# A change to a kernel

A Trainium2 kernel in raw Bass. Each change is traced through the code before it is run; then its result is given, and at the end why.

## The inputs

From the reference program:

~~~python
kernel_name = 'mk_xattn_ffn_d1_seqx_r4_8d5bec'
~~~

The reference program's inputs, by name, type and shape:

~~~text
x: float32 [64, 128, 256]
ctx_768: float32 [64, 128, 192]
L0_xattn_Wq: float32 [256, 1024]
L0_xattn_Wk: float32 [192, 1024]
L0_xattn_Wv: float32 [192, 1024]
L0_xattn_Wo: float32 [1024, 256]
L0_xattn_bo: float32 [256]
L0_xattn_q_down: float32 [256, 32]
L0_xattn_q_up: float32 [32, 1024]
L0_xattn_q_alpha: float32 [1]
L0_xattn_k_down: float32 [192, 32]
L0_xattn_k_up: float32 [32, 1024]
L0_xattn_k_alpha: float32 [1]
L0_xattn_v_down: float32 [192, 32]
L0_xattn_v_up: float32 [32, 1024]
L0_xattn_v_alpha: float32 [1]
L0_xattn_o_down: float32 [1024, 32]
L0_xattn_o_up: float32 [32, 256]
L0_xattn_o_alpha: float32 [1]
L0_xattn_Wk_ipa: float32 [192, 1024]
L0_xattn_Wv_ipa: float32 [192, 1024]
L0_ffn_w1: float32 [1024, 256]
L0_ffn_conv_w: float32 [1024, 1, 3]
L0_ffn_conv_b: float32 [1024]
L0_ffn_w2: float32 [256, 1024]
~~~

## The kernel

This version passes the check below. Parts that the changes do not touch are left out, as marked.

~~~python
from contextlib import ExitStack
import concourse.bass as bass
from concourse import mybir
F32 = mybir.dt.float32
F32R = mybir.dt.float32r
BF16 = mybir.dt.bfloat16
ALU = mybir.AluOpType
ACT = mybir.ActivationFunctionType
AX = mybir.AxisListType
P = 128
SEQS, TOK, DM = 64, 128, 256
CD = 192
HEADS, DH = 16, 64
ID = HEADS * DH
RANK = 32
IPA = 4
ORG = TOK - IPA
HID = 1024
NB = 4
GROUPS = SEQS // NB
T = NB * TOK
PAIRS = HEADS // 2
QUADS = HEADS // 4
CHUNKS = QUADS * NB
HALVES = 2 * CHUNKS
CT = HID // P
LN_EPS = 1e-5
CLIP = 1e-5
MAGIC = 12582912.0
UNITS = 2 + 6 * QUADS
U_Q, U_K, U_V = (0, 3), (1, 4), (2, 5)
N_STATS, N_VAR, N_POW, N_NORM = 0, 2, 3, 5
N_XT = 8
N_CSPLIT = 8
# ... lines 35 to 40 stand in the diff
M_QT, M_BC1 = 12, 13
M_F1 = 14
M_TILE = (0, 1, 3, 4, 6, 7, 9, 10)
M_HMAX = M_F1 + M_TILE[-1] + 4
# ... lines 45 to 47 left out
Q2_DVE = len(range(0, CT, 3))
FINISH_HALVES = M_F2[1] + 2
class At:
    def __init__(self, off, reg=None, lo=None, hi=None):
        self.off, self.reg = off, reg
        self.lo, self.hi = (off, off) if reg is None else (lo, hi)
    def shift(self, k):
        return At(self.off + k, self.reg, self.lo + k, self.hi + k)
    def exists(self, first=0):
        return self.lo >= first and self.hi < GROUPS
    def count(self, per, k):
        return per * self.off + k if self.reg is None else self.reg * per + (per * self.off + k)
# ... lines 60 to 65 left out
def need(eng, sem, value):
    if isinstance(value, int) and value <= 0:
        return
    eng.wait_ge(sem, value)
# ... lines 70 to 79 left out
def program(nc, x, ctxT, cipaT, Wq, Wk, Wv, Wo, bo, q_downT, q_up, k_downT, k_up, v_downT, v_up, o_downT, o_up,
            alphas, Wk_ipa, Wv_ipa, w1T, conv_w, conv_b, w2T, out):
    with ExitStack() as ctx:
        def sb(name, shape, dt=F32):
            return ctx.enter_context(nc.sbuf_tensor(name, shape, dt))
        def sem(name):
            return ctx.enter_context(nc.semaphore(name))
        WQ = [sb(f"WQ{i}", [P, 2, ID], F32R) for i in "hl"]
# ... lines 88 to 92 left out
        W1 = sb("W1", [P, 2, HID], BF16)
        W2 = sb("W2", [P, CT, DM], BF16)
        BO = sb("BO", [P, DM])
        CW = sb("CW", [P, CT, 3])
        CB = sb("CB", [P, CT])
        WD = sb("WD", [P, 2])
        IDF = sb("IDF", [P, P])
        IDB = sb("IDB", [P, P], BF16)
        ONES = sb("ONES", [P, P])
# ... lines 102 to 109 left out
        QM = sb("QM", [P, PAIRS, 2, T])
# ... lines 111 to 119 left out
        X2 = sb("X2", [P, NB, DM])
        Q1T = sb("Q1T", [P, 2, T], BF16)
        BC = sb("BC", [P, T])
        GBS = sb("GBS", [P, 4, NB, TOK])
        GB = [GBS[:, i] for i in range(4)]
        H = sb("H", [P, CT, T])
        BS = [sb(f"BS{i}", [P, NB, 6]) for i in range(2)]
# ... lines 127 to 133 left out
        SMALL = sb("SMALL", [P, 8])
# ... lines 135 to 140 left out
        PS = ctx.enter_context(nc.psum_tensor("PS", [P, 8, 512], F32))
# ... lines 142 to 146 left out
        psF = PS[:, 7, :]
        consts, factors_zero, ident = sem("consts"), sem("factors_zero"), sem("ident")
        small_in = sem("small_in")
        w_in = [sem(f"w_in{i}") for i in range(5)]
        du_full, du_used = sem("du_full"), sem("du_used")
        wsum, wsum_all, wscale = sem("wsum"), sem("wsum_all"), sem("wscale")
        w_high, w_low = sem("w_high"), sem("w_low")
        wq_steps = sem("wq_steps")
        kv_full, kv_used, ipa_out = sem("kv_full"), sem("kv_used"), sem("ipa_out")
        zeroed = sem("zeroed")
# ... lines 157 to 162 left out
        c_split = sem("c_split")
# ... lines 164 to 181 left out
        f2_full, fin_done = sem("f2_full"), sem("fin_done")
        out_done = sem("out_done")
        vipa_dram = nc.dram_tensor("v_ipa_rows", [SEQS * IPA, ID], F32, kind="Internal").ap()
        kipa_dram = nc.dram_tensor("k_ipa_columns", [GROUPS, P, PAIRS * NB * IPA], F32, kind="Internal").ap()
# ... lines 186 to 205 stand in the diff
                du.append((q_dn_t, k, q_up_t, c, wq_raw[:, k, 512 * c:512 * c + 512], 0))
        for k, (a, b) in enumerate(((wk_raw, wv_raw), (wkr_raw, wvr_raw))):
            for c in range(2):
                du.append((k_dn_t, k, k_up_t, c, a[:, 512 * c:512 * c + 512], 1))
                du.append((v_dn_t, k, v_up_t, c, b[:, 512 * c:512 * c + 512], 2))
        DU_O = len(du)
        DU_N = DU_O + 4
        splits = [(wq_raw[:, k, :], WQ[0][:, k, :], WQ[1][:, k, :], DH ** -0.5) for k in range(2)]
        splits += [(wk_raw, WK[0][:], WK[1][:], 1.0), (wv_raw, WV[0][:], WV[1][:], 1.0),
                   (wkr_raw, WKR[0][:], WKR[1][:], 1.0), (wvr_raw, WVR[0][:], WVR[1][:], 1.0)]
        splits += [(wo_raw[:, 4 * k:4 * k + 4, :], WO[0][:, 4 * k:4 * k + 4, :], WO[1][:, 4 * k:4 * k + 4, :], 1.0) for k in range(2)]
        du_of_split = [2, 4, 7, 8, 11, 12, 14, 16]
# ... lines 218 to 249 stand in the diff
            def project(g, n):
                if n == 0:
                    need(sp, unit_full, g.count(UNITS, 2 - UNITS))
                    sp.dma_start(XIN[:], seqs(x, g)).then_inc(x_in, 16)
                    need(sp, c_split, g.count(2, 0))
                    i = g.off if g.reg is None else g.reg + g.off
                    sp.dma_start(CRAW[:], ctxT[i][0:P, :]).then_inc(c_in, 16)
                    sp.dma_start(RRAW[0:64, :], ctxT[i][P:CD, :]).then_inc(c_in, 16)
                    sp.dma_start(RRAW[64:128, :], ctxT[i][P:CD, :]).then_inc(c_in, 16)
                if n == N_KI:
                    need(sp, kipa_in, g.count(QUADS, 0))
                    i = g.off if g.reg is None else g.reg + g.off
                    sp.dma_start(KI[:].rearrange("p k n -> p (k n)"), kipa_dram[i]).then_inc(ki_in, 16)
                q = quad_at(n - N_K[0])
                if q is not None:
                    need(sp, o_full, g.count(CHUNKS, 4 * q + NB - CHUNKS))
                    rows_of = vipa_dram.rearrange("(g b j) n -> g j b n", b=NB, j=IPA)
                    i = g.off if g.reg is None else g.reg + g.off
                    sp.dma_start(V[ORG:TOK, :, 256 * q:256 * q + 256],
                                 rows_of[i][:, :, 256 * q:256 * q + 256]).then_inc(vipa_in[q], 16)
            def attend(g, n):
                if n == 12 and g.exists():
                    need(sp, x2_done, g.count(2, 0))
                    sp.dma_start(XRES[:], seqs(x, g)).then_inc(xres_in, 16)
            def finish(g, n):
# ... lines 275 to 281 stand in the diff
                if g.exists():
                    project(g, n + HALVES)
                if g.shift(1).exists(1):
                    project(g.shift(1), n)
                if g.shift(-2).exists():
                    finish(g.shift(-2), n + HALVES)
                if g.shift(-1).exists():
                    finish(g.shift(-1), n)
            run_groups(sp, steps)
            sp.wait_ge(out_done, 16 * GROUPS)
# ... lines 292 to 322 stand in the diff
            def project(g, n):
                if n == N_XT:
                    pe.wait_ge(ln1_done, g.count(1, 1))
                    for k in range(2):
                        bank = unit(g, k)
                        for b in range(NB):
                            m = pe.transpose(bank[:, TOK * b:TOK * b + TOK], XIN[:, b, P * k:P * k + P], IDF[:])
                        m.then_inc(unit_full, 1)
                for a in range(2):
                    q = quad_at(n - N_Q[a])
                    if q is not None:
# ... lines 334 to 336 left out
                        bank = unit(g, 2 + 6 * q + U_Q[a])
# ... lines 338 to 342 left out
                    if q is not None:
                        tile = slice(P * (2 * q + a), P * (2 * q + a) + P)
                        pe.wait_ge(c_split, g.count(2, 2))
                        bank = unit(g, 2 + 6 * q + U_K[a])
# ... lines 347 to 351 left out
                    if q is not None:
                        bank = unit(g, 2 + 6 * q + U_V[a])
# ... lines 354 to 411 left out
            def finish(g, n):
                if n == M_QT:
                    pe.wait_ge(q1_done, g.count(1, 1))
                    need(pe, fin_done, g.count(2, 0))
                    bank = psF.bitcast(BF16).rearrange("p (k b t) -> p k b t", k=2, b=NB)
# ... lines 417 to 420 left out
                if n == M_BC1:
                    pe.wait_ge(diag_done, g.count(2, 1))
                    pe.wait_ge(q1t_done, g.count(1, 1))
                    mm(psF, ONES[:], DIAG.rearrange("p b t -> p (b t)"), start=True, stop=True).then_inc(bc_full, 1)
                j = tile_at(n - M_F1)
                if 0 <= j < CT:
                    if j == 0:
                        pe.wait_ge(bc_done, g.count(2, 1))
                    else:
                        pe.wait_ge(g_done, g.count(CT, j))
# ... lines 431 to 438 left out
                if n == M_BC2:
                    pe.wait_ge(diag_done, g.count(2, 2))
                    mm(psF, ONES[:], DIAG.rearrange("p b t -> p (b t)"), start=True, stop=True).then_inc(bc_full, 1)
                for c in range(2):
                    if n == M_F2[c]:
                        if c == 0:
                            pe.wait_ge(q2_done, g.count(CT, CT))
                        else:
                            pe.wait_ge(fin_done, g.count(2, 1))
                        for b in range(2):
                            tok = slice(TOK * (2 * c + b), TOK * (2 * c + b) + TOK)
# ... lines 450 to 467 stand in the diff
                    project(g.shift(1), n)
                if g.shift(-2).exists():
                    finish(g.shift(-2), n + HALVES)
                if g.shift(-1).exists():
                    finish(g.shift(-1), n)
# ... lines 473 to 489 stand in the diff
                    need(act, unit_full, g.count(UNITS, 0))
                    act.activation(CTH[0][:], CRAW[:], ACT.Identity)
                    act.activation(CTR[:], RRAW[:], ACT.Identity).then_inc(c_high, 1)
                if n == N_XT:
                    for k in range(2):
                        act.wait_ge(unit_full, g.count(UNITS, k + 1))
                        act.activation(XT[0][:, k, :], psU[k], ACT.Identity).then_inc(xt_high, 1)
                for a in range(2):
                    q = quad_at(n - N_Q[a] - 1)
                    if q is not None:
                        u = 2 + 6 * q + U_Q[a]
                        act.wait_ge(unit_full, g.count(UNITS, u + 1))
                        act.activation(QM[0:64, 2 * q + a, 0, :], psU[u % 2][0:64, :], ACT.Identity)
                        act.activation(QM[64:128, 2 * q + a, 1, :], psU[u % 2][64:128, :], ACT.Identity).then_inc(unit_free[u % 2], 1)
                    q = quad_at(n - N_K[a] - 1)
                    if q is not None:
                        u = 2 + 6 * q + U_K[a]
                        act.wait_ge(unit_full, g.count(UNITS, u + 1))
                        act.activation(KT[:, 2 * q + a, :, 0:ORG], psU[u % 2].rearrange("p (b t) -> p b t", b=NB)[:, :, 0:ORG],
                                       ACT.Identity).then_inc(unit_free[u % 2], 1)
                q = quad_at(n - N_V[1] - 1)
                if q is not None:
                    u = 2 + 6 * q + U_V[1]
                    act.wait_ge(unit_full, g.count(UNITS, u + 1))
                    act.activation(V[0:ORG, 2:4, 256 * q:256 * q + 256],
                                   psU[u % 2][0:ORG, :].rearrange("p (b n) -> p b n", b=2), ACT.Identity).then_inc(unit_free[u % 2], 1)
            def attend(g, n, half_of):
                s = n // 2
                gc, c = chunk_at(g, s - 2)
                if half_of == "pt" and gc.exists():
                    act.wait_ge(t_full, gc.count(CHUNKS, c + 1))
                    act.activation(PT[:], psT, ACT.Identity).then_inc(pt_done, 1)
                gc, c = chunk_at(g, s - 3)
                if half_of == "ot" and gc.exists():
                    act.wait_ge(o_full, gc.count(CHUNKS, c + 1))
                    act.activation(OT[0][c % 2][:], psO, ACT.Identity).then_inc(ot_high, 1)
# ... lines 526 to 531 left out
            def finish(g, n):
                if n == M_QT + 1:
                    act.wait_ge(q1t_full, g.count(1, 1))
                    act.activation(Q1T[:].rearrange("p k t -> p (k t)"), psF.bitcast(BF16), ACT.Identity).then_inc(q1t_done, 1)
                for c, m in enumerate((M_BC1 + 1, M_BC2 + 1)):
                    if n == m:
# ... lines 538 to 540 left out
                        else:
                            act.wait_ge(g_done, g.count(CT, CT))
                        act.activation(BC[:], psF, ACT.Identity).then_inc(bc_done, 1)
                j = tile_at(n - M_F1 - 1)
                if 0 <= j < CT:
                    act.wait_ge(g_done, g.count(CT, j + 1))
                    if j < NB:
                        need(act, out_done, g.count(16, 0))
                    act.activation(H[:, j, :].rearrange("p (b t) -> p b t", b=NB), GB[j % 4], ACT.Identity,
                                   bias=CB[:, j:j + 1], scale=CW[:, j, 1:2]).then_inc(t1_done, 1)
                j = tile_at(n - M_F1 - 3)
                if 0 <= j < CT:
# ... lines 553 to 561 stand in the diff
                if n % 2 == 0:
                    attend(g, n, "pt")
                    attend(g, n, "ot")
                if g.exists():
                    project(g, n + HALVES)
                if g.shift(1).exists(1):
                    project(g.shift(1), n)
                if g.shift(-2).exists():
                    finish(g.shift(-2), n + HALVES)
                if g.shift(-1).exists():
                    finish(g.shift(-1), n)
                if n % 2 == 0:
                    attend(g, n, "exp")
# ... lines 575 to 634 stand in the diff
                for b in range(NB):
                    m = dve.bn_aggr(MV[i][:, b, :], BS[i][:, b, :])
                m.then_inc(mv_sem, 1)
                dve.wait_ge(mv_sem, g.count(1, 1))
                dve.tensor_scalar(VE[i][:], MV[i][:, :, 1], LN_EPS, None, ALU.add).then_inc(var_sem, 1)
            def normalise(i, dst, src):
                for b in range(NB):
                    m = dve.tensor_scalar(dst[:, b, :], src[:, b, :], MV[i][:, b, 0:1], RS[i][:, b:b + 1],
                                          ALU.subtract, ALU.mult)
                return m
            def scales(g, i, clip, levels, worth):
                step = lambda k: dve.wait_ge(quant[i], g.count(4, k))
# ... lines 647 to 650 left out
                dve.reciprocal(AR[i][:], AM[i][:]).then_inc(quant[i], 1)
                step(3)
                dve.tensor_scalar(AS[i][:], AR[i][:], levels, None, ALU.mult).then_inc(quant[i], 1)
# ... lines 654 to 657 left out
            def project(g, n):
                if n in (N_STATS, N_STATS + 1):
                    if n == N_STATS:
                        dve.wait_ge(x_in, g.count(16, 16))
                    for b in range(2 * (n - N_STATS), 2 * (n - N_STATS) + 2):
                        m = dve.bn_stats(BS[0][:, b, :], XIN[:, b, :])
                    if n == N_STATS + 1:
                        m.then_inc(ln1_stats, 1)
                if n == N_VAR:
                    variance(g, 0, ln1_stats, ln1_mv, ln1_var)
                if n == N_NORM:
                    dve.wait_ge(ln1_rstd, g.count(1, 1))
                    normalise(0, XIN, XIN).then_inc(ln1_done, 1)
                if n == N_CSPLIT:
                    dve.wait_ge(c_high, g.count(1, 1))
                    dve.tensor_tensor(CTR[64:128, :], RRAW[64:128, :], CTR[64:128, :].bitcast(F32), ALU.subtract).then_inc(c_split, 1)
                if n == N_XT + 1:
                    for k in range(2):
                        dve.wait_ge(xt_high, g.count(2, k + 1))
                        dve.tensor_tensor(XT[1][:, k, :], psU[k], XT[0][:, k, :].bitcast(F32), ALU.subtract).then_inc(unit_free[k], 1)
                q = quad_at(n - N_V[0] - 1)
                if q is not None:
                    u = 2 + 6 * q + U_V[0]
                    dve.wait_ge(unit_full, g.count(UNITS, u + 1))
                    dve.tensor_copy(V[0:ORG, 0:2, 256 * q:256 * q + 256],
                                    psU[u % 2][0:ORG, :].rearrange("p (b n) -> p b n", b=2)).then_inc(unit_free[u % 2], 1)
            def attend_low(g, s):
                gc, c = chunk_at(g, s - 3)
                if gc.exists():
                    dve.wait_ge(ot_high, gc.count(CHUNKS, c + 1))
                    dve.tensor_tensor(OT[1][c % 2][:], psO, OT[0][c % 2][:].bitcast(F32), ALU.subtract).then_inc(ot_done, 1)
            def attend(g, s):
                gc, c = chunk_at(g, s - 1)
                if g.exists():
                    dve.wait_ge(s_full, g.count(CHUNKS, s + 1))
                    dve.tensor_reduce(MX[s % 2][:, 4:8], psS[:, :, ORG:TOK], AX.X, ALU.max, negate=True).then_inc(max_done, 1)
                    dve.tensor_reduce(MX[s % 2][:, 0:4], psS[:, :, 0:ORG], AX.X, ALU.max, negate=True)
                if gc.exists():
                    dve.wait_ge(exp_done, gc.count(CHUNKS, c + 1))
                    dve.tensor_reduce(SU[c % 2][:, 4:8], SM[c % 2][:, :, ORG:TOK], AX.X, ALU.add).then_inc(sum_done, 1)
                if g.exists():
                    dve.wait_ge(max_done, g.count(CHUNKS, s + 1))
                    dve.tensor_tensor(SM[s % 2][:, :, ORG:TOK], psS[:, :, ORG:TOK],
                                      MX[s % 2][:, 4:8].unsqueeze(2).broadcast_to([P, 4, IPA]), ALU.add).then_inc(sub_done, 1)
                if gc.exists():
                    dve.wait_ge(sum_done, gc.count(CHUNKS, c + 1))
                    dve.reciprocal(RC[c % 2][:], SU[c % 2][:]).then_inc(rec_done, 1)
            def finish(g, n):
# ... lines 706 to 712 left out
                for c in range(2):
                    if n == M_X2[c]:
# ... lines 715 to 717 left out
                        dve.tensor_tensor(X2[:, 2 * c:2 * c + 2, :], psY[c], XRES[:, 2 * c:2 * c + 2, :], ALU.add).then_inc(x2_done, 1)
# ... lines 719 to 724 left out
                if n == M_NORM:
                    dve.wait_ge(ln2_rstd, g.count(1, 1))
                    normalise(1, XN2, X2).then_inc(ln2_done, 1)
                    dve.wait_ge(ln2_done, g.count(1, 1))
                    dve.tensor_reduce(AR[0][:], XN2, AX.X, ALU.max, apply_absolute_value=True).then_inc(quant[0], 1)
                if n == M_NORM + 1:
# ... lines 731 to 736 left out
                    dve.tensor_scalar(Q1, XN2, MAGIC, None, ALU.subtract).then_inc(q1_done, 1)
                j = tile_at(n - M_F1 - 2)
                if 0 <= j < CT:
                    dve.wait_ge(t2_done, g.count(CT, j + 1))
                    y = H[:, j, :].rearrange("p (b t) -> p b t", b=NB)
                    dve.scalar_tensor_tensor(out=y[:, :, 0:TOK - 1], in0=GB[j % 4][:, :, 1:TOK], scalar=CW[:, j, 2:3],
                                              in1=y[:, :, 0:TOK - 1], op0=ALU.mult, op1=ALU.add).then_inc(t3_done, 1)
                j = tile_at(n - M_F1 - 1)
                if 0 <= j < CT:
                    dve.wait_ge(t1_done, g.count(CT, j + 1))
                    y = H[:, j, :].rearrange("p (b t) -> p b t", b=NB)
                    dve.scalar_tensor_tensor(out=y[:, :, 1:TOK], in0=GB[j % 4][:, :, 0:TOK - 1], scalar=CW[:, j, 0:1],
                                             in1=y[:, :, 1:TOK], op0=ALU.mult, op1=ALU.add).then_inc(t2_done, 1)
                j = tile_at(n - M_F1)
                if 0 <= j < CT:
                    dve.wait_ge(f1_full, g.count(CT, j + 1))
                    if j == 0:
                        dve.wait_ge(bc_done, g.count(2, 1))
                    if j >= 4:
                        dve.wait_ge(h_done, g.count(CT, j - 3))
                    dve.tensor_tensor(GB[j % 4].rearrange("p b t -> p (b t)"), psF, BC[:], ALU.mult).then_inc(g_done, 1)
                j = tile_at(n - M_F1 - 3)
                if 0 <= j < CT:
                    dve.wait_ge(th_done, g.count(CT, j + 1))
                    y = H[:, j, :].rearrange("p (b t) -> p b t", b=NB)
                    dve.scalar_tensor_tensor(out=y, in0=GB[j % 4], scalar=1.0, in1=y, op0=ALU.add, op1=ALU.mult).then_inc(h_done, 1)
                if n in (M_HMAX, M_HMAX + 1):
                    if n == M_HMAX:
                        dve.wait_ge(h_done, g.count(CT, CT))
                    for b in range(2 * (n - M_HMAX), 2 * (n - M_HMAX) + 2):
                        dve.tensor_reduce(HM[:, b, :], H[:, :, TOK * b:TOK * b + TOK].rearrange("p j t -> p t j"), AX.X, ALU.max,
                                          apply_absolute_value=True).then_inc(hm_done, 1)
                if n == M_HT:
                    dve.wait_ge(ht_full, g.count(1, 1))
                    dve.tensor_reduce(AR[1][:], psF.rearrange("p (b c) -> p b c", b=NB), AX.X, ALU.max).then_inc(quant[1], 1)
                    scales(g, 1, 2 * CLIP, 127.0, 1.0 / 254.0)
                for j in range(0, CT, 3):
                    if n == M_Q2 + j // 3:
                        dve.wait_ge(bc_done, g.count(2, 2))
                        if j >= 4:
                            dve.wait_ge(q2_done, g.count(CT, j - 3))
                        dve.tensor_tensor(GB[j % 4].rearrange("p b t -> p (b t)"), H[:, j, :], BC[:], ALU.mult).then_inc(q2_scaled[0], 1)
                for j in range(CT):
                    if n == M_Q2 + j // 3:
                        if j % 3 == 0:
                            dve.wait_ge(q2_scaled[0], g.count(Q2_DVE, j // 3 + 1))
                        else:
# ... lines 784 to 795 stand in the diff
                    project(g, n + HALVES)
                if g.shift(1).exists(1):
                    project(g.shift(1), n)
                if g.shift(-1).exists():
                    finish(g.shift(-1), n)
# ... lines 801 to 806 stand in the diff
                               pattern=[[-1, P]], channel_multiplier=1).then_inc(ident, 1)
            pool.wait_ge(ident, 2)
            pool.tensor_copy(IDB[:], IDF[:]).then_inc(ident, 1)
            pool.wait_ge(consts, 1)
            def carrier(g, i):
                if g.reg is not None:
                    pool.tensor_tensor(IDLE[1][:, i:i + 1], HALF[:, 0:1], HALF[:, 0:1], ALU.add)
            def project(g, n):
                if n == N_POW:
                    pool.wait_ge(ln1_var, g.count(1, 1))
                    pool.tensor_tensor(RS[0][:], VE[0][:], HALF[:], ALU.pow).then_inc(ln1_rstd, 1)
                if n == N_CSPLIT:
                    pool.wait_ge(c_high, g.count(1, 1))
                    pool.tensor_tensor(CTH[1][:], CRAW[:], CTH[0][:].bitcast(F32), ALU.subtract).then_inc(c_split, 1)
                q = quad_at(n - N_V[0])
                if q is not None:
                    pool.wait_ge(ki_in, g.count(16, 16))
                    need(pool, s_full, g.count(CHUNKS, 4 * q + NB - CHUNKS))
                    carrier(g, q)
                    for a in range(2 * q, 2 * q + 2):
                        m = pool.tensor_copy(KT[:, a, :, ORG:TOK], KI[:, a, :].rearrange("p (b j) -> p b j", b=NB))
                    m.then_inc(kipa_in, 1)
            def attend(g, n):
                s, half = divmod(n, 2)
                gc, c = chunk_at(g, s - 1)
                if half == 0 and gc.exists():
                    pool.wait_ge(rec_done, gc.count(CHUNKS, c + 1))
                    for i, part in enumerate((SM[c % 2][:, :, 0:ORG], SM[c % 2][:, :, ORG:TOK])):
                        shape = [P, 4, (ORG, IPA)[i]]
                        m = pool.tensor_tensor(part, part, RC[c % 2][:, 4 * i:4 * i + 4].unsqueeze(2).broadcast_to(shape), ALU.mult)
                    m.then_inc(p_done, 1)
            def finish(g, n):
                if n == M_POW:
                    pool.wait_ge(ln2_var, g.count(1, 1))
                    pool.tensor_tensor(RS[1][:], VE[1][:], HALF[:], ALU.pow).then_inc(ln2_rstd, 1)
                for j in range(CT):
                    if n == M_Q2 + j // 3 and j % 3:
                        pool.wait_ge(bc_done, g.count(2, 2))
# ... lines 845 to 855 stand in the diff
                    b = (n - 16) // 2
                    pool.wait_ge(xres_in, g.count(16, 16))
                    pool.tensor_tensor(XRES[:, b, :], XRES[:, b, :], BO[:], ALU.add).then_inc(xres_done, 1)
            def steps(g, n):
                if g.exists():
                    project(g, n + HALVES)
                if g.shift(-2).exists():
                    finish(g.shift(-2), n + HALVES)
# ... lines 864 to 898 left out
~~~

## The check

Each version is built for the chip and then run in the instruction-level simulator with its race detector on. The run must end, and the outputs must be finite and agree with the reference within bounds. A version can fail by a data race, a semaphore race, a deadlock, NaN or inf, wrong values, a read of memory that it has not written, or a refusal by the build. The simulator fills memory that was never written with NaN and refuses most reads of bytes that still belong to an earlier tile.

## Change 1, to the kernel above

~~~diff
--- before.py
+++ after.py
@@ -35,6 +35,9 @@
 N_KI = 6
 N_Q, N_K, N_V = (10, 14), (11, 15), (13, 16)
 N_QUAD = (0, 8, 16, 23)
+TERNARY = 5
+TERNARY_SUM = TERNARY + 4
+EARLY_HALVES = N_XT + 2
 M_X2 = (5, 7)
 M_STATS = 7
 M_POW, M_NORM = 9, 10
@@ -186,20 +189,20 @@
         qm_flat = QM[:].rearrange("p a b t -> p (a b t)")
         wq_raw = qm_flat[:, 0:2048].rearrange("p (k n) -> p k n", k=2)
         wk_raw, wkr_raw, wv_raw, wvr_raw = (qm_flat[:, 2048 + 1024 * i:3072 + 1024 * i] for i in range(4))
-        w1_raw = qm_flat[:, 6144:8192]
+        q_up_t, k_up_t = (qm_flat[:, 6144 + 1024 * i:7168 + 1024 * i] for i in range(2))
         kt_flat = KT[:].rearrange("p a b t -> p (a b t)")
-        w2_raw = kt_flat[:, 0:2048]
+        v_up_t, o_dn_t = (kt_flat[:, 2048 + 1024 * i:3072 + 1024 * i] for i in range(2))
+        x2_flat = X2[:].rearrange("p b d -> p (b d)")
+        q_dn_t, k_dn_t, v_dn_t, o_up_t = (x2_flat[:, 256 * i:256 * i + 256] for i in range(4))
+        wo_raw = GBS[:].rearrange("p i b t -> p (i b t)").rearrange("p (k n) -> p k n", k=PAIRS)
         v_flat = V[:].rearrange("p b n -> p (b n)")
         wki_raw, wkir_raw, wvi_raw, wvir_raw = (v_flat[:, 1024 * i:1024 * i + 1024] for i in range(4))
-        h_flat = H[:].rearrange("p a t -> p (a t)")
-        wo_raw = GBS[:].rearrange("p i b t -> p (i b t)").rearrange("p (k n) -> p k n", k=PAIRS)
-        ki_all = h_flat[:, 0:2048].rearrange("p (g k n) -> p g k n", g=GROUPS, k=PAIRS)
-        q_up_t, k_up_t, v_up_t, o_dn_t = (h_flat[:, 1024 * i:1024 * i + 1024] for i in range(4))
-        x2_flat = X2[:].rearrange("p b d -> p (b d)")
-        q_dn_t, k_dn_t, v_dn_t, o_up_t = (x2_flat[:, 256 * i:256 * i + 256] for i in range(4))
         ci_t = SM[0][:].rearrange("p a t -> p (a t)")[:, 0:256]
         cir_t = SM[1][:].rearrange("p a t -> p (a t)")[:, 0:256]
-        vi_t = kt_flat[:, 2048:4096].rearrange("p (a n) -> p a n", a=2)
+        h_flat = H[:].rearrange("p a t -> p (a t)")
+        ki_all = h_flat[:, 0:2048].rearrange("p (g k n) -> p g k n", g=GROUPS, k=PAIRS)
+        vi_t = h_flat[:, 2048:4096].rearrange("p (a n) -> p a n", a=2)
+        w1_raw, w2_raw = h_flat[:, 0:2048], h_flat[:, 2048:4096]
         du = []
         for k in range(2):
             for c in range(2):
@@ -218,32 +221,6 @@
         block = ctx.enter_context(nc.Block())
         @block.sync
         def _(sp):
-            def rows(t, r, src):
-                return sp.dma_start(t[0:r, :], src)
-            sp.wait_ge(factors_zero, 1)
-            for t, src in ((q_dn_t, q_downT), (k_dn_t[:, 0:CD], k_downT), (v_dn_t[:, 0:CD], v_downT),
-                           (k_dn_t[:, CD:256], k_downT[:, P:CD]), (v_dn_t[:, CD:256], v_downT[:, P:CD]),
-                           (q_up_t, q_up), (k_up_t, k_up), (v_up_t, v_up), (o_dn_t, o_downT), (o_up_t, o_up)):
-                rows(t, RANK, src).then_inc(small_in, 16)
-            sp.dma_start(SMALL[:, 0:4], alphas.broadcast_to([P, 4])).then_inc(small_in, 16)
-            sp.dma_start(BO[:], bo.broadcast_to([P, DM])).then_inc(small_in, 16)
-            sp.dma_start(CW[:], conv_w).then_inc(small_in, 16)
-            sp.dma_start(CB[:], conv_b).then_inc(small_in, 16)
-            sp.dma_start(wq_raw, Wq.rearrange("(k p) n -> p k n", p=P)).then_inc(w_in[0], 16)
-            for t, tr, src in ((wk_raw, wkr_raw, Wk), (wv_raw, wvr_raw, Wv)):
-                sp.dma_start(t, src[0:P, :]).then_inc(w_in[1], 16)
-                sp.dma_start(tr[0:64, :], src[P:CD, :]).then_inc(w_in[1], 16)
-                sp.dma_start(tr[64:128, :], src[P:CD, :]).then_inc(w_in[1], 16)
-            sp.dma_start(wo_raw, Wo.rearrange("(k p) n -> p k n", p=P)).then_inc(w_in[2], 16)
-            sp.dma_start(w1_raw.rearrange("p (k n) -> p k n", k=2), w1T.rearrange("(k p) n -> p k n", p=P)).then_inc(w_in[3], 16)
-            sp.dma_start(w2_raw.rearrange("p (k n) -> p k n", k=CT), w2T.rearrange("(k p) n -> p k n", p=P)).then_inc(w_in[3], 16)
-            for t, tr, src in ((wki_raw, wkir_raw, Wk_ipa), (wvi_raw, wvir_raw, Wv_ipa), (ci_t, cir_t, cipaT)):
-                sp.dma_start(t, src[0:P, :]).then_inc(w_in[4], 16)
-                sp.dma_start(tr[0:64, :], src[P:CD, :]).then_inc(w_in[4], 16)
-            sp.wait_ge(kv_used, 12)
-            sp.dma_start(kipa_dram.rearrange("g p (k n) -> p g k n", k=PAIRS), ki_all).then_inc(ipa_out, 16)
-            sp.dma_start(vipa_dram.rearrange("(a p) n -> p a n", p=P), vi_t).then_inc(ipa_out, 16)
-            sp.wait_ge(ipa_out, 32)
             def seqs(t, g):
                 v = t.rearrange("(g b) t d -> g t b d", b=NB)
                 return v[g.off if g.reg is None else g.reg + g.off]
@@ -275,7 +252,32 @@
                 if n == FINISH_HALVES - 1:
                     sp.wait_ge(fin_done, g.count(2, 2))
                     sp.dma_start(seqs(out, g), OUTT).then_inc(out_done, 16)
-            for n in range(HALVES):
+            for n in range(EARLY_HALVES):
+                project(At(0), n)
+            sp.dma_start(wq_raw, Wq.rearrange("(k p) n -> p k n", p=P)).then_inc(w_in[0], 16)
+            sp.wait_ge(factors_zero, 3)
+            for t, src in ((q_dn_t, q_downT), (q_up_t, q_up), (k_dn_t[:, 0:CD], k_downT), (v_dn_t[:, 0:CD], v_downT),
+                           (k_dn_t[:, CD:256], k_downT[:, P:CD]), (v_dn_t[:, CD:256], v_downT[:, P:CD]),
+                           (k_up_t, k_up), (v_up_t, v_up), (o_dn_t, o_downT), (o_up_t, o_up)):
+                sp.dma_start(t[0:RANK, :], src).then_inc(small_in, 16)
+            for t, src in ((SMALL[:, 0:4], alphas.broadcast_to([P, 4])), (BO[:], bo.broadcast_to([P, DM])),
+                           (CW[:], conv_w), (CB[:], conv_b)):
+                sp.dma_start(t, src).then_inc(small_in, 16)
+            for t, tr, src in ((wk_raw, wkr_raw, Wk), (wv_raw, wvr_raw, Wv)):
+                sp.dma_start(t, src[0:P, :]).then_inc(w_in[1], 16)
+                sp.dma_start(tr[0:64, :], src[P:CD, :]).then_inc(w_in[1], 16)
+                sp.dma_start(tr[64:128, :], src[P:CD, :]).then_inc(w_in[1], 16)
+            for t, tr, src in ((wki_raw, wkir_raw, Wk_ipa), (ci_t, cir_t, cipaT), (wvi_raw, wvir_raw, Wv_ipa)):
+                sp.dma_start(t, src[0:P, :]).then_inc(w_in[4], 16)
+                sp.dma_start(tr[0:64, :], src[P:CD, :]).then_inc(w_in[4], 16)
+            sp.dma_start(wo_raw, Wo.rearrange("(k p) n -> p k n", p=P)).then_inc(w_in[2], 16)
+            sp.wait_ge(kv_used, 12)
+            sp.dma_start(kipa_dram.rearrange("g p (k n) -> p g k n", k=PAIRS), ki_all).then_inc(ipa_out, 16)
+            sp.dma_start(vipa_dram.rearrange("(a p) n -> p a n", p=P), vi_t).then_inc(ipa_out, 16)
+            sp.wait_ge(ipa_out, 32)
+            sp.dma_start(w1_raw.rearrange("p (k n) -> p k n", k=2), w1T.rearrange("(k p) n -> p k n", p=P)).then_inc(w_in[3], 16)
+            sp.dma_start(w2_raw.rearrange("p (k n) -> p k n", k=CT), w2T.rearrange("(k p) n -> p k n", p=P)).then_inc(w_in[3], 16)
+            for n in range(EARLY_HALVES, HALVES):
                 project(At(0), n)
             def steps(g, n):
                 attend(g, n)
@@ -292,31 +294,6 @@
         @block.tensor
         def _(pe):
             mm = pe.matmul
-            pe.wait_ge(small_in, 14 * 16)
-            for i in range(DU_N):
-                need(pe, du_used, i - 4)
-                bank = PS[:, i % 5, :]
-                if i < DU_O:
-                    dn, k, up, c, _, _ = du[i]
-                    mm(bank, dn[:, P * k:P * k + P], up[:, 512 * c:512 * c + 512], start=True, stop=True).then_inc(du_full, 1)
-                else:
-                    for a in range(2):
-                        k = 2 * (i - DU_O) + a
-                        m = mm(bank[:, DM * a:DM * a + DM], o_dn_t[:, P * k:P * k + P], o_up_t, start=True, stop=True)
-                    m.then_inc(du_full, 1)
-            pe.wait_ge(wsum, 2)
-            mm(PS[:, 5, 0:2], ONES[:], SMALL[:, 4:6], start=True, stop=True).then_inc(wsum_all, 1)
-            pe.wait_ge(w_in[4], 6 * 16)
-            for i in range(12):
-                need(pe, kv_used, i - 1)
-                bank = PS[:, 6 + i % 2, :]
-                if i < PAIRS:
-                    mm(bank[:, 0:256], wki_raw[:, P * i:P * i + P], ci_t, start=True, stop=False)
-                    mm(bank[:, 0:256], wkir_raw[0:64, P * i:P * i + P], cir_t[0:64, :], start=False, stop=True).then_inc(kv_full, 1)
-                else:
-                    a, c = divmod(i - PAIRS, 2)
-                    mm(bank, ci_t[:, P * a:P * a + P], wvi_raw[:, 512 * c:512 * c + 512], start=True, stop=False)
-                    mm(bank, cir_t[0:64, P * a:P * a + P], wvir_raw[0:64, 512 * c:512 * c + 512], start=False, stop=True).then_inc(kv_full, 1)
             def unit(g, u):
                 need(pe, unit_free[u % 2], g.count(UNITS // 2, u // 2))
                 return psU[u % 2]
@@ -450,18 +427,54 @@
                             for j in range(CT):
                                 m = mm(psF[:, DM * b:DM * b + DM], Q2[j][:, tok], W2[:, j, :], start=(j == 0), stop=(j == CT - 1))
                         m.then_inc(f2_full, 1)
-            pe.wait_ge(w_low, len(splits))
             pe.wait_ge(ident, 3)
-            pe.wait_ge(du_used, DU_N)
-            pe.wait_ge(wscale, 1)
+            for n in range(EARLY_HALVES):
+                project(At(0), n)
+            pe.wait_ge(small_in, 14 * 16)
+            def lora_product(i):
+                need(pe, du_used, i - 4)
+                bank = PS[:, i % 5, :]
+                if i < DU_O:
+                    dn, k, up, c, _, _ = du[i]
+                    mm(bank, dn[:, P * k:P * k + P], up[:, 512 * c:512 * c + 512], start=True, stop=True).then_inc(du_full, 1)
+                else:
+                    for a in range(2):
+                        k = 2 * (i - DU_O) + a
+                        m = mm(bank[:, DM * a:DM * a + DM], o_dn_t[:, P * k:P * k + P], o_up_t, start=True, stop=True)
+                    m.then_inc(du_full, 1)
+            for i in range(DU_O):
+                lora_product(i)
+            pe.wait_ge(w_in[4], 6 * 16)
+            pe.wait_ge(du_used, DU_O)
+            for i in range(12):
+                need(pe, kv_used, i - 2)
+                bank = PS[:, i % 3, :]
+                if i < PAIRS:
+                    mm(bank[:, 0:256], wki_raw[:, P * i:P * i + P], ci_t, start=True, stop=False)
+                    mm(bank[:, 0:256], wkir_raw[0:64, P * i:P * i + P], cir_t[0:64, :], start=False, stop=True).then_inc(kv_full, 1)
+                else:
+                    a, c = divmod(i - PAIRS, 2)
+                    mm(bank, ci_t[:, P * a:P * a + P], wvi_raw[:, 512 * c:512 * c + 512], start=True, stop=False)
+                    mm(bank, cir_t[0:64, P * a:P * a + P], wvir_raw[0:64, 512 * c:512 * c + 512], start=False, stop=True).then_inc(kv_full, 1)
             pe.wait_ge(kv_used, 12)
-            for n in range(HALVES):
+            for i in range(DU_O, DU_N):
+                lora_product(i)
+            pe.wait_ge(w_low, 6)
+            for n in range(EARLY_HALVES, HALVES):
                 project(At(0), n)
             pe.wait_ge(zeroed, 2)
-            pe.wait_ge(wscale, 4)
+            pe.wait_ge(w_low, len(splits))
+            def ternary(g, n):
+                if g.off == 0 and n == TERNARY_SUM:
+                    pe.wait_ge(wsum, 2)
+                    mm(psF[:, 0:2], ONES[:], SMALL[:, 4:6], start=True, stop=True).then_inc(wsum_all, 1)
+                if g.off == 1 and n == 0:
+                    pe.wait_ge(wscale, 4)
             def steps(g, n):
                 attend(g, n)
                 attend_out(g, n)
+                if g.reg is None:
+                    ternary(g, n)
                 if g.exists():
                     project(g, n + HALVES)
                 if g.shift(1).exists(1):
@@ -473,17 +486,6 @@
             run_groups(pe, steps)
         @block.scalar
         def _(act):
-            for i, (raw, high, _, factor) in enumerate(splits):
-                act.wait_ge(du_used, du_of_split[i])
-                act.activation(high, raw, ACT.Identity, scale=factor).then_inc(w_high, 1)
-            for i in range(12):
-                act.wait_ge(kv_full, i + 1)
-                bank = PS[:, 6 + i % 2, :]
-                if i < PAIRS:
-                    act.activation(ki_all[:, :, i, :], bank[:, 0:256].rearrange("p (g n) -> p g n", g=GROUPS), ACT.Identity).then_inc(kv_used, 1)
-                else:
-                    a, c = divmod(i - PAIRS, 2)
-                    act.activation(vi_t[:, a, 512 * c:512 * c + 512], bank, ACT.Identity).then_inc(kv_used, 1)
             def project(g, n):
                 if n == N_CSPLIT:
                     act.wait_ge(c_in, g.count(48, 48))
@@ -553,9 +555,27 @@
                     act.wait_ge(t3_done, g.count(CT, j + 1))
                     act.activation(GB[j % 4], H[:, j, :].rearrange("p (b t) -> p b t", b=NB), ACT.Tanh,
                                    scale=0.5).then_inc(th_done, 1)
-            for n in range(HALVES):
-                if n == N_Q[0]:
-                    act.wait_ge(zeroed, 2)
+            for n in range(EARLY_HALVES):
+                project(At(0), n)
+            def high_part(i):
+                raw, high, _, factor = splits[i]
+                act.wait_ge(du_used, du_of_split[i])
+                act.activation(high, raw, ACT.Identity, scale=factor).then_inc(w_high, 1)
+            for i in range(6):
+                high_part(i)
+            for i in range(12):
+                act.wait_ge(kv_full, i + 1)
+                bank = PS[:, i % 3, :]
+                if i < PAIRS:
+                    act.activation(ki_all[:, :, i, :], bank[:, 0:256].rearrange("p (g n) -> p g n", g=GROUPS), ACT.Identity).then_inc(kv_used, 1)
+                else:
+                    a, c = divmod(i - PAIRS, 2)
+                    act.activation(vi_t[:, a, 512 * c:512 * c + 512], bank, ACT.Identity).then_inc(kv_used, 1)
+            for i in range(6, len(splits)):
+                high_part(i)
+            act.wait_ge(w_low, 6)
+            act.wait_ge(du_used, DU_N)
+            for n in range(EARLY_HALVES, HALVES):
                 project(At(0), n)
             act.wait_ge(small_in, 14 * 16)
             def steps(g, n):
@@ -575,60 +595,10 @@
             run_groups(act, steps)
         @block.vector
         def _(dve):
-            dve.memset(x2_flat, 0.0)
-            dve.memset(h_flat, 0.0).then_inc(factors_zero, 1)
+            dve.memset(x2_flat, 0.0).then_inc(factors_zero, 1)
             dve.memset(ONES[:], 1.0)
             dve.memset(HALF[:], -0.5).then_inc(consts, 1)
-            dve.wait_ge(small_in, 14 * 16)
-            dve.tensor_scalar(SMALL[:, 0:4], SMALL[:, 0:4], 1.0 / RANK, None, ALU.mult).then_inc(wq_steps, 1)
-            dve.wait_ge(wq_steps, 1)
-            dve.wait_ge(w_in[0], 16)
-            dve.wait_ge(w_in[1], 6 * 16)
-            dve.wait_ge(w_in[2], 16)
-            low = 0
-            def low_part(i):
-                raw, high, lo_, factor = splits[i]
-                dve.wait_ge(w_high, i + 1)
-                dve.scalar_tensor_tensor(out=lo_, in0=raw, scalar=factor, in1=high.bitcast(F32),
-                                         op0=ALU.mult, op1=ALU.subtract).then_inc(w_low, 1)
-            for i in range(DU_N):
-                dve.wait_ge(du_full, i + 1)
-                bank = PS[:, i % 5, :]
-                if i < DU_O:
-                    raw, k = du[i][4], du[i][5]
-                else:
-                    a = 2 * (i - DU_O)
-                    raw, k, bank = wo_raw[:, a:a + 2, :], 3, bank.rearrange("p (a n) -> p a n", a=2)
-                dve.scalar_tensor_tensor(out=raw, in0=bank, scalar=SMALL[:, k:k + 1], in1=raw,
-                                         op0=ALU.mult, op1=ALU.add).then_inc(du_used, 1)
-                while low < len(splits) and du_of_split[low] + 3 <= i:
-                    low_part(low)
-                    low += 1
-            while low < len(splits):
-                low_part(low)
-                low += 1
-            dve.wait_ge(w_in[3], 32)
-            for i, raw in enumerate((w1_raw, w2_raw)):
-                dve.tensor_reduce(SMALL[:, 4 + i:5 + i], raw, AX.X, ALU.add, apply_absolute_value=True).then_inc(wsum, 1)
-            dve.wait_ge(wsum_all, 1)
-            dve.tensor_scalar(WD[:], PS[:, 5, 0:2], 1.0 / (HID * DM), CLIP, ALU.mult, ALU.max).then_inc(wscale, 1)
-            dve.wait_ge(wscale, 1)
-            dve.reciprocal(SMALL[:, 6:8], WD[:]).then_inc(wscale, 1)
-            dve.wait_ge(wscale, 2)
-            for i, raw in enumerate((w1_raw, w2_raw)):
-                dve.tensor_scalar(raw, raw, SMALL[:, 6 + i:7 + i], MAGIC, ALU.mult, ALU.add).then_inc(wq_steps, 1)
-            for i, raw in enumerate((w1_raw, w2_raw)):
-                dve.wait_ge(wq_steps, 2 + i)
-                dve.tensor_scalar(raw, raw, MAGIC, 1.0, ALU.subtract, ALU.min).then_inc(wq_steps, 1)
-            for i, (raw, w) in enumerate(((w1_raw, W1), (w2_raw, W2))):
-                dve.wait_ge(wq_steps, 4 + i)
-                dve.tensor_scalar(w[:].rearrange("p a n -> p (a n)"), raw, -1.0, None, ALU.max).then_inc(wscale, 1)
-            dve.wait_ge(wscale, 4)
-            dve.memset(QM[0:64, :, 1, :], 0.0).then_inc(zeroed, 1)
-            dve.memset(QM[64:128, :, 0, :], 0.0).then_inc(zeroed, 1)
-            dve.wait_ge(kv_used, 12)
-            def stats(g, i, src, b):
-                dve.bn_stats(BS[i][:, b, :], src[:, b, :])
+            dve.memset(qm_flat[:, 6144:8192], 0.0).then_inc(factors_zero, 1)
             def variance(g, i, stats_sem, mv_sem, var_sem):
                 dve.wait_ge(stats_sem, g.count(1, 1))
                 dve.memset(IDLE[0][:, i:i + 1], 0.0)
@@ -784,12 +754,79 @@
                             dve.wait_ge(q2_scaled[1], g.count(CT - Q2_DVE, j - j // 3))
                         dve.tensor_scalar(Q2[j], GB[j % 4].rearrange("p b t -> p (b t)"), MAGIC, MAGIC,
                                           ALU.add, ALU.subtract).then_inc(q2_done, 1)
-            for n in range(HALVES):
+            for n in range(EARLY_HALVES):
                 project(At(0), n)
+            dve.wait_ge(small_in, 14 * 16)
+            dve.tensor_scalar(SMALL[:, 0:4], SMALL[:, 0:4], 1.0 / RANK, None, ALU.mult).then_inc(wq_steps, 1)
+            dve.wait_ge(wq_steps, 1)
+            dve.wait_ge(w_in[0], 16)
+            low = 0
+            def low_part(i):
+                raw, high, lo_, factor = splits[i]
+                dve.wait_ge(w_high, i + 1)
+                dve.scalar_tensor_tensor(out=lo_, in0=raw, scalar=factor, in1=high.bitcast(F32),
+                                         op0=ALU.mult, op1=ALU.subtract).then_inc(w_low, 1)
+            for i in range(DU_N):
+                dve.wait_ge(du_full, i + 1)
+                bank = PS[:, i % 5, :]
+                if i == 4:
+                    dve.wait_ge(w_in[1], 6 * 16)
+                if i == DU_O:
+                    while low < 6:
+                        low_part(low)
+                        low += 1
+                    dve.wait_ge(w_in[2], 16)
+                if i < DU_O:
+                    raw, k = du[i][4], du[i][5]
+                else:
+                    a = 2 * (i - DU_O)
+                    raw, k, bank = wo_raw[:, a:a + 2, :], 3, bank.rearrange("p (a n) -> p a n", a=2)
+                dve.scalar_tensor_tensor(out=raw, in0=bank, scalar=SMALL[:, k:k + 1], in1=raw,
+                                         op0=ALU.mult, op1=ALU.add).then_inc(du_used, 1)
+                while low < 6 and du_of_split[low] + 3 <= i:
+                    low_part(low)
+                    low += 1
+            dve.wait_ge(kv_used, 12)
+            for i in range(6, len(splits)):
+                low_part(i)
+            for n in range(EARLY_HALVES, HALVES):
+                project(At(0), n)
+            raws = ((w1_raw, W1), (w2_raw, W2))
+            def ternary_abs(i):
+                dve.wait_ge(w_in[3], 32)
+                dve.tensor_reduce(SMALL[:, 4 + i:5 + i], raws[i][0], AX.X, ALU.add, apply_absolute_value=True).then_inc(wsum, 1)
+            def ternary_scale():
+                dve.wait_ge(wsum_all, 1)
+                dve.tensor_scalar(WD[:], psF[:, 0:2], 1.0 / (HID * DM), CLIP, ALU.mult, ALU.max).then_inc(wscale, 1)
+                dve.wait_ge(wscale, 1)
+                dve.reciprocal(SMALL[:, 6:8], WD[:]).then_inc(wscale, 1)
+            def ternary_round(i):
+                dve.wait_ge(wscale, 2)
+                dve.tensor_scalar(raws[i][0], raws[i][0], SMALL[:, 6 + i:7 + i], MAGIC, ALU.mult, ALU.add).then_inc(wq_steps, 1)
+            def ternary_min(i):
+                dve.wait_ge(wq_steps, 2 + i)
+                dve.tensor_scalar(raws[i][0], raws[i][0], MAGIC, 1.0, ALU.subtract, ALU.min).then_inc(wq_steps, 1)
+            def ternary_max(i):
+                dve.wait_ge(wq_steps, 4 + i)
+                dve.tensor_scalar(raws[i][1][:].rearrange("p a n -> p (a n)"), raws[i][0], -1.0, None, ALU.max).then_inc(wscale, 1)
+            def ternary(n):
+                step = (n - TERNARY) // 2 if n >= TERNARY and (n - TERNARY) % 2 == 0 else None
+                if step in (0, 1):
+                    ternary_abs(step)
+                if step == 3:
+                    ternary_scale()
+                if step in (4, 5):
+                    ternary_round(step - 4)
+                if step in (6, 7):
+                    ternary_min(step - 6)
+                if step in (8, 9):
+                    ternary_max(step - 8)
             def steps(g, n):
                 if n % 2 == 0:
                     attend(g, n // 2)
                     attend_low(g, n // 2)
+                if g.reg is None and g.off == 0:
+                    ternary(n)
                 if g.shift(-2).exists():
                     finish(g.shift(-2), n + HALVES)
                 if g.exists():
@@ -801,6 +838,7 @@
             run_groups(dve, steps)
         @block.gpsimd
         def _(pool):
+            pool.memset(kt_flat[:, 2048:4096], 0.0).then_inc(factors_zero, 1)
             pool.memset(IDF[:], 0.0).then_inc(ident, 1)
             pool.wait_ge(ident, 1)
             pool.affine_select(out=IDF[:], in_=IDF[:], compare_op=ALU.not_equal, fill=1.0, base=0,
@@ -845,11 +883,17 @@
                         if j >= 4:
                             pool.wait_ge(q2_done, g.count(CT, j - 3))
                         pool.tensor_tensor(GB[j % 4].rearrange("p b t -> p (b t)"), H[:, j, :], BC[:], ALU.mult).then_inc(q2_scaled[1], 1)
-            for n in range(HALVES):
-                if n == N_V[0]:
-                    pool.wait_ge(kv_used, 12)
-                    pool.wait_ge(ipa_out, 32)
-                    pool.wait_ge(wscale, 4)
+            for n in range(EARLY_HALVES):
+                project(At(0), n)
+            pool.wait_ge(w_low, 6)
+            pool.wait_ge(du_used, DU_O)
+            pool.wait_ge(c_split, 2)
+            pool.memset(QM[0:64, :, 1, :], 0.0).then_inc(zeroed, 1)
+            pool.wait_ge(zeroed, 1)
+            pool.memset(QM[64:128, :, 0, :], 0.0).then_inc(zeroed, 1)
+            pool.wait_ge(zeroed, 2)
+            pool.wait_ge(du_used, DU_N)
+            for n in range(EARLY_HALVES, HALVES):
                 project(At(0), n)
             def residual(g, n):
                 if n in (16, 18, 20, 22) and g.exists():
~~~

### Trace

1. Hunks in order.
 - Constants: `TERNARY = 5`, `TERNARY_SUM = 9`, `EARLY_HALVES = N_XT + 2` = 10.
 - Views: `q_up_t`, `k_up_t` go to QM 6144..8191; `v_up_t`, `o_dn_t` to KT 2048..4095; `vi_t`, `w1_raw`, `w2_raw` into H.
 - SP: the loading block and `sp.wait_ge(ipa_out, 32)` move behind ten early halves of `project(At(0), n)`.
 - PE: products follow the early halves; the kv products use banks 0..2 instead of 6 and 7; the column-sum matmul moves to `psF`.
 - ACT: splits and kv evacuation follow the early halves; `zeroed` is no longer waited on.
 - DVE: the weight chain splits, and the ternary steps interleave with group 0.
 - Pool: a KT memset, the QM zeroing, and the group 0 waits `kv_used`, `ipa_out`, `wscale` removed.

2. `factors_zero`. SP waits for 3. The increments are DVE `memset(x2_flat)`, DVE `memset(qm_flat[:, 6144:8192])` and Pool `memset(kt_flat[:, 2048:4096])`, which makes 3. These regions hold all the factor tiles: four 256-wide in X2, two 1024-wide in QM, two in KT. Partitions 32..127 are therefore zero before the K=128 products. `wq_raw` is loaded before that wait, but lies at QM 0..2047, outside the memset. The order of factors is covered.

3. LoRA products. `DU_O` = 4 + 8 = 12 and `DU_N` = 16. Product i uses bank i%5 with `need(pe, du_used, i - 4)`. At i=5, bank 0 needs product 0 consumed, `du_used` >= 1; at i=15 the same bank needs `du_used` >= 11, so product 10 is consumed. For splits, wk has indices 4 and 6, so 7 is right; wvr ends at index 11, so 12 is right; the two halves of wo need 14 and 16.

4. Kv products. Bank i%3 with `need(pe, kv_used, i - 2)`: at i=3, bank 0 requires 1; at i=11, bank 2 requires 9, which means index 8 was read. Before them stands `pe.wait_ge(du_used, DU_O)`, so no LoRA result remains in banks 0..2. After them `pe.wait_ge(kv_used, 12)` precedes products 12..15 in banks 2, 3, 4, 0. Could the early transposes in `psU` share one of these banks with a DVE read still going on? The definition of `psU` is left out; no fault can be read from the printed lines.

5. Deadlock question for the shared start. SP issues x and context loads in half 0, and group 0's `need` values are zero or negative (`2 - UNITS` = -24). Pool raises `ln1_rstd` at n=3, DVE waits for it at n=5 and raises `ln1_done`, PE transposes at n=8, ACT raises `xt_high` at n=8, DVE consumes it at n=9. `c_split` gets one increment from DVE and one from Pool at n=8. All of this needs only `consts`, `ident` and loads issued by then. The cycle closes nowhere in the ten halves.

6. What else does SP do within halves 0..9? `project` has a branch `if n == N_KI:` with `N_KI = 6`. Since 6 < 10, `for n in range(EARLY_HALVES): project(At(0), n)` takes it. Its guard is `need(sp, kipa_in, g.count(QUADS, 0))`, and `count(4, 0)` for offset 0 is 0, so `need` returns without a wait. Then `sp.dma_start(KI[:]..., kipa_dram[i])` runs with i = 0.

7. Who writes `kipa_dram` before that? It is declared `kind="Internal"`, so no input fills it. The only printed writer is `sp.dma_start(kipa_dram.rearrange(...), ki_all).then_inc(ipa_out, 16)`, and it now stands after the early loop, behind `sp.wait_ge(kv_used, 12)`. SP runs this code in order, so on every schedule the read of `kipa_dram[0]` is issued before its source even exists: `ki_all` depends on `wki_raw`, loaded later by the same queue. In the old text the whole `range(HALVES)` loop followed `sp.wait_ge(ipa_out, 32)`; that wait used to cover this read, and the move took it away.

8. Could KI be loaded again for group 0? The second loop is `range(EARLY_HALVES, HALVES)`, from 10 up, so n=6 does not recur for `At(0)`. Pool waits `ki_in` >= 16, met by this premature load, and copies KI into `KT[:, a, :, ORG:TOK]`. Group 0's IPA keys would be unwritten filler (NaN in the simulator). The filler would enter the scores.

9. SP does not wait for `ki_in` before the later write of `kipa_dram`. The Trainium skill's page "DMA: Bandwidth & Descriptors" states that DMAs on the same queue are ordered only by a wait on the completion semaphore. The premature read itself comes earlier in the run than that write, which needs 12 kv evacuations.

10. Does the vipa load share this fault? It starts at `quad_at(n - N_K[0])` with `N_K[0]` = 11, in the second loop after `ipa_out` 32. The removed Pool wait on `ipa_out` is covered for V by SP's own order.

11. Zeroing of QM. Pool waits `w_low` 6 and `du_used` 12, after which wq, wk, wkr, wv, wvr raws and the up-factors in QM have been consumed. ACT starts its QM writes only after `w_low` 6 and `du_used` 16, in halves `[0:64, ..., 0, :]` and `[64:128, ..., 1, :]`, disjoint from the memset halves. PE waits `zeroed` 2 before the steps.

12. H and the ternary chain. `w1_raw`, `w2_raw` are loaded after `ipa_out` 32, hence after `ki_all` and `vi_t` have been stored. DVE steps at n = 5, 7, 11, 13, 15, 17, 19, 21, 23 use `wsum` 2, `wscale` 1, 2, 4, `wq_steps` 3, 5. PE's sum at n=9 of group 0 waits `wsum` 2, met at n=7; `wscale` 4 is awaited at group 1's start. In `psF`, group 0's finish starts only one group later. No fault shows here.

13. Weighing. One fault is certain: SP's half 6 reads `kipa_dram[0]` before any write. It precedes the NaN that would reach the scores. The forecast is a failure first met as a read of never-written memory; a report as NaN is the next most likely form.

Verdict before the run: it reads memory that it has not written, or goes out of bounds (chance of passing: 3 in 100).

### Result

The version produced NaN or inf.

~~~text
NonfiniteError: k_ipa_columns has 16384 nan elements, 100%
~~~

## Trying a fix

Steps 6 and 7 found this fault. `k_ipa_columns` is `kipa_dram`, and 16384 is one group's slice, 128 partitions times `PAIRS * NB * IPA` = 128, entirely NaN. The `N_KI` load must fall behind `sp.wait_ge(ipa_out, 32)`; half 10 supplies that and still precedes Pool's half 13.

~~~diff
--- before.py
+++ after.py
@@ -33,5 +33,5 @@
 N_XT = 8
 N_CSPLIT = 8
-N_KI = 6
+N_KI = 10
 N_Q, N_K, N_V = (10, 14), (11, 15), (13, 16)
 N_QUAD = (0, 8, 16, 23)
~~~

Half 10 is the first half of SP's second loop, so the group 0 load follows both stores and their completion wait. Later groups keep the `kipa_in` guard, whose count is complete by half 4, and Pool reads KI from half 13, so no new wait cycle appears. The remaining risk is a fault the NaN stop hid, most likely a bank or buffer alias defined in left-out lines; the printed reuse of QM, KT, V and H recounts cleanly. Chance of passing: 85 in 100.

The patched version passed the check.

The run confirms that a KI load in half 10, behind `ipa_out` 32, removes the NaN; it was not run on a chip. The patch cures the order for group 0. It also moves the load from half 6 to 10 in each later group, giving up four halves of lead before Pool's half 13. Issuing only group 0's load after the wait would keep `N_KI = 6` for the others. The banks of `psU` stay unprinted.

## Why change 1 failed

The deciding rule comes from the code: the store that fills an `Internal` tensor must finish before a load of it is issued. Before the change, `sp.wait_ge(ipa_out, 32)` stood ahead of all of group 0's halves and protected this load.

A chip would be harmed (not run there): leftover DRAM bytes would become group 0's IPA keys, because half 6 never recurs for `At(0)`.

The trace in hindsight. Steps 6 to 8 decided it. Step 13 expected the report as a read of never-written memory; the run reported the NaN filler in that same read.

Step 12's list of counts is incomplete and, read as DVE's waits, wrong: `ternary_min` and `ternary_max` wait for `wq_steps` 2, 3, 4 and 5, and DVE itself waits on `wscale` only for 1 and 2. DVE raises `wsum` to 2 and `wscale` to 4, but PE is the one that waits for those; DVE waits for `wsum_all` 1.

Step 9 is too broad on queue order: within one ring a later write does come after an earlier read. The run did not report a race on `kipa_dram`. In the patched version the read follows `ipa_out` 32.

Step 4 left `psU` open on unprinted lines; the pass showed no fault there.

To carry over. When a prologue loop is split and its first part is moved ahead of a wait, evaluate each `if n == ...` branch that falls in that part and check that the data it reads has been produced by then, especially where its own guard is a count that is zero for the first group.
